# Softmax normalisation moved to GpSimd, ahead of the probability transposes, in a hand-synchronised cross-attention kernel

A Trainium2 kernel in raw Bass, reviewed for correctness before it was run.

## The reference

~~~python
import numpy as np
import jax
import jax.numpy as jnp
def _softmax(x, axis=-1):
    return jax.nn.softmax(x, axis=axis)
def _gelu(x):
    return jax.nn.gelu(x, approximate=True)
def _silu(x):
    return jax.nn.silu(x)
def _sigmoid(x):
    return jax.nn.sigmoid(x)
def _layernorm(x, axis=-1, eps=1e-05):
    m = jnp.mean(x, axis=axis, keepdims=True)
    v = jnp.var(x, axis=axis, keepdims=True)
    return (x - m) / jnp.sqrt(v + eps)
def _scatter_add(tgt, idx, src, axis=0):
    return tgt.at[idx].add(src)
def _segment_sum(src, seg, n):
    return jax.ops.segment_sum(src, seg, n)
kernel_name = 'mk_xattn_seq_d1_seqx_r4_582dd6'
def setup_inputs(seed: int=0):
    np.random.seed(seed)
    _w = jnp.asarray
    def _rec_inputs():
        import jax
        import jax.numpy as jnp
        _rk = jax.random.key(seed)
        x = -0.0003929 + 0.9999 * jax.random.normal(jax.random.fold_in(_rk, 1), (8, 256, 1024), jnp.float32)
        _lenS = 256 - jax.random.randint(jax.random.fold_in(_rk, 7), (8,), 0, max(1, 256 // 4) + 1, jnp.int32)
        _lenS2 = 256 - jax.random.randint(jax.random.fold_in(_rk, 8), (8,), 0, max(1, 256 // 4) + 1, jnp.int32)
        _ctx_4096P = jax.random.normal(jax.random.fold_in(_rk, 11), (8, 16, 1024), jnp.float32)
        _ctx_4096c = jax.random.dirichlet(jax.random.fold_in(_rk, 511), 0.3 * jnp.ones((16,), jnp.float32), (8, 256))
        _ctx_4096t = jnp.einsum('bsk,bkd->bsd', _ctx_4096c, _ctx_4096P)
        _ctx_4096t = _ctx_4096t * jax.lax.rsqrt(jnp.mean(jnp.square(_ctx_4096t)) + 1e-12) * 0.953939
        ctx_4096 = 2.81802e-05 + 1.00001 * (_ctx_4096t + 0.3 * jax.random.normal(jax.random.fold_in(_rk, 611), (8, 256, 1024), jnp.float32))
        return (x, ctx_4096)
    x, ctx_4096 = _rec_inputs()
    def _L0_xattn_setup():
        import jax, jax.numpy as jnp
        import numpy as np
        H = 1024
        NH = 32
        NKV = 8
        HD = H // NH
        R = 16
        SCALING = 32.0 / 16.0
        def _lora_linear(x, W, A, B):
            return x @ W + SCALING * (x @ A @ B)
        key = jax.random.key(seed)
        ks = jax.random.split(key, 16)
        d = {'hidden_states': jax.random.normal(ks[0], (4, 256, H), jnp.float32), 'traces': jax.random.normal(ks[1], (4, 256, H), jnp.float32), 'Wq': jax.random.normal(ks[2], (H, H), jnp.float32) * 0.02, 'Aq': jax.random.normal(ks[3], (H, R), jnp.float32) * 0.02, 'Bq': jax.random.normal(ks[4], (R, H), jnp.float32) * 0.02, 'Wk': jax.random.normal(ks[5], (H, NKV * HD), jnp.float32) * 0.02, 'Ak': jax.random.normal(ks[6], (H, R), jnp.float32) * 0.02, 'Bk': jax.random.normal(ks[7], (R, NKV * HD), jnp.float32) * 0.02, 'Wv': jax.random.normal(ks[8], (H, NKV * HD), jnp.float32) * 0.02, 'Av': jax.random.normal(ks[9], (H, R), jnp.float32) * 0.02, 'Bv': jax.random.normal(ks[10], (R, NKV * HD), jnp.float32) * 0.02, 'Wo': jax.random.normal(ks[11], (H, H), jnp.float32) * 0.02, 'Ao': jax.random.normal(ks[12], (H, R), jnp.float32) * 0.02, 'Bo': jax.random.normal(ks[13], (R, H), jnp.float32) * 0.02}
        return d
    _L0_xattn_all = _L0_xattn_setup()
    _L0_xattn_in = {k: v for k, v in _L0_xattn_all.items() if k in ('Wq', 'Aq', 'Bq', 'Wk', 'Ak', 'Bk', 'Wv', 'Av', 'Bv', 'Wo', 'Ao', 'Bo')}
    del _L0_xattn_all
    return {'x': x, 'ctx_4096': ctx_4096, 'L0_xattn_Wq': _L0_xattn_in['Wq'], 'L0_xattn_Aq': _L0_xattn_in['Aq'], 'L0_xattn_Bq': _L0_xattn_in['Bq'], 'L0_xattn_Wk': _L0_xattn_in['Wk'], 'L0_xattn_Ak': _L0_xattn_in['Ak'], 'L0_xattn_Bk': _L0_xattn_in['Bk'], 'L0_xattn_Wv': _L0_xattn_in['Wv'], 'L0_xattn_Av': _L0_xattn_in['Av'], 'L0_xattn_Bv': _L0_xattn_in['Bv'], 'L0_xattn_Wo': _L0_xattn_in['Wo'], 'L0_xattn_Ao': _L0_xattn_in['Ao'], 'L0_xattn_Bo': _L0_xattn_in['Bo']}
def reference(x, ctx_4096, L0_xattn_Wq, L0_xattn_Aq, L0_xattn_Bq, L0_xattn_Wk, L0_xattn_Ak, L0_xattn_Bk, L0_xattn_Wv, L0_xattn_Av, L0_xattn_Bv, L0_xattn_Wo, L0_xattn_Ao, L0_xattn_Bo):
    import jax
    import jax.numpy as jnp
    def _L0_xattn_ref(hidden_states, traces, Wq, Aq, Bq, Wk, Ak, Bk, Wv, Av, Bv, Wo, Ao, Bo):
        import jax, jax.numpy as jnp
        import numpy as np
        H = 1024
        NH = 32
        NKV = 8
        HD = H // NH
        R = 16
        SCALING = 32.0 / 16.0
        def _lora_linear(x, W, A, B):
            return x @ W + SCALING * (x @ A @ B)
        bsz, q_len, _ = hidden_states.shape
        t_len = traces.shape[1]
        groups = NH // NKV
        q = _lora_linear(hidden_states, Wq, Aq, Bq).reshape(bsz, q_len, NH, HD)
        q = jnp.transpose(q, (0, 2, 1, 3))
        k = _lora_linear(traces, Wk, Ak, Bk).reshape(bsz, t_len, NKV, HD)
        v = _lora_linear(traces, Wv, Av, Bv).reshape(bsz, t_len, NKV, HD)
        k = jnp.transpose(k, (0, 2, 1, 3))
        v = jnp.transpose(v, (0, 2, 1, 3))
        k = jnp.repeat(k, groups, axis=1)
        v = jnp.repeat(v, groups, axis=1)
        scores = jnp.einsum('bhqd,bhtd->bhqt', q, k) / jnp.sqrt(jnp.asarray(HD, q.dtype))
        attn = jax.nn.softmax(scores, axis=-1)
        context = jnp.einsum('bhqt,bhtd->bhqd', attn, v)
        context = jnp.transpose(context, (0, 2, 1, 3)).reshape(bsz, q_len, H)
        out = _lora_linear(context, Wo, Ao, Bo)
        return hidden_states + out
    x = _L0_xattn_ref(x, ctx_4096, L0_xattn_Wq, L0_xattn_Aq, L0_xattn_Bq, L0_xattn_Wk, L0_xattn_Ak, L0_xattn_Bk, L0_xattn_Wv, L0_xattn_Av, L0_xattn_Bv, L0_xattn_Wo, L0_xattn_Ao, L0_xattn_Bo)
    return x
_drawn_inputs = setup_inputs
def setup_inputs(seed=0):
    import zlib
    import numpy as np
    out = dict(_drawn_inputs(seed))
    spreads = {}
    factors = {'L0_xattn_Aq': 8.0, 'L0_xattn_Bq': 8.0, 'L0_xattn_Ak': 8.0, 'L0_xattn_Bk': 8.0}
    for name, (base, spread) in spreads.items():
        noise = np.random.default_rng([zlib.crc32(name.encode()), seed]).standard_normal(out[name].shape)
        drawn = base * np.exp(spread * noise) if base else spread * noise
        out[name] = jnp.asarray(drawn.astype(out[name].dtype))
    for name, factor in factors.items():
        out[name] = (out[name] * factor).astype(out[name].dtype)
    return out
~~~

## The kernel before

This version passed the check below.

Parts that the change does not touch are left out, as marked.

~~~python
from contextlib import ExitStack
import concourse.bass as bass
from concourse import mybir
P = 128
NB = 8
S = 256
D = 1024
KT = D // P
HD = 32
NG = 8
GH = 4
KV = NG * HD
R = 4
LORA_SCALE = 2.0
SCORE_SCALE = float(HD) ** -0.5
SLOTS = 4 * NG
AHEAD = 4
FIRST = 3
GROUP_MM = 3 * KT
FILL = 9
DMA = 16
F32 = mybir.dt.float32
F32R = mybir.dt.float32r
ALU = mybir.AluOpType
ACT = mybir.ActivationFunctionType
AXIS = mybir.AxisListType.X
PROLOGUE = [("k", 0, 0), ("k", 1, 0), ("v", 0, 0), ("q", 0, 0), ("q", 1, 0), ("q", 2, 0),
            ("q", 3, 0), ("v", 1, 0)]
PRO_Q = 3
BODY = [("q", 4, 0), ("q", 5, 0), ("k", 0, 1), ("q", 6, 0), ("q", 7, 0), ("k", 1, 1),
        ("q", 0, 1), ("q", 1, 1), ("q", 2, 1), ("q", 3, 1), ("v", 0, 1), ("v", 1, 1)]
LAST = [g for g in BODY if g[2] == 0]
PRO = len(PROLOGUE)
PER = len(BODY)
SPLITS_PER = sum(g[0] != "v" for g in BODY)
SPLITS_PRO = sum(g[0] != "v" for g in PROLOGUE)
assert PER * GROUP_MM == SLOTS * FILL
FOLD_KV, FOLD_Q, FOLD_O = 0, KT, 3 * KT
FOLDS = 5 * KT
W_RING = 6
def xattn(nc, xt, ct, xn, wq, wkv, wo, a4, b4kv, b4q, b4o, out):
    with ExitStack() as ctx:
        def sb(name, shape, dt):
            return ctx.enter_context(nc.sbuf_tensor(name, shape, dt))
        def sem(name):
            return ctx.enter_context(nc.semaphore(name))
        w_hl = [sb("w_hi", [P, KT, D], F32R), sb("w_lo", [P, KT, D], F32R)]
        wkv_hl = [sb("wkv_hi", [P, KT, 2 * KV], F32R), sb("wkv_lo", [P, KT, 2 * KV], F32R)]
        x_hl = [sb("x_hi", [P, KT, S], F32R), sb("x_lo", [P, KT, S], F32R)]
        c_hl = [sb("c_hi", [P, KT, S], F32R), sb("c_lo", [P, KT, S], F32R)]
        raw = sb("raw", [P, 4, 2 * S], F32)
        q_stage = sb("q_stage", [P, 2, 2, S], F32R)
        k_stage = sb("k_stage", [P, 2, 2, S], F32R)
        q_stack = sb("q_stack", [P, 2, GH, S], F32R)
        k_stack = sb("k_stack", [P, NG, S], F32R)
        v_sb = sb("v_sb", [P, 2, KV], F32)
        probs = sb("probs", [P, 4, 2, S], F32)
        probs_t = sb("probs_t", [P, 2, 2, GH, S], F32)
        neg_max = sb("neg_max", [P, 4, 2], F32)
        sums = sb("sums", [P, 2, 2, GH], F32)
        rsums = sb("rsums", [P, 2, GH], F32)
        spread = sb("spread", [P, 2, 2, P], F32)
        rrow = sb("rrow", [P, S], F32)
        ctx_stage = sb("ctx_stage", [P, 2, S], F32)
        ident = sb("ident", [P, P], F32)
        half_ident = sb("half_ident", [P, P], F32)
        lora = sb("lora", [P, 2, D], F32R)
        w_sum = sb("w_sum", [P, 2, 512], F32)
        probs_flat = probs[:].rearrange("p a b c -> p (a b c)")
        pt_flat = probs_t[:].rearrange("p a b c d -> p (a b c d)")
        lora_kv_a = q_stack[:].rearrange("p a b c -> p (a b c)")
        lora_kv_b = k_stack[:].rearrange("p a b -> p (a b)")
        w_raw = [pt_flat[:, 512 * i:512 * (i + 1)] for i in range(W_RING)]
        w_raw_o = [raw[:, i, :] for i in range(4)]
        b_kv_raw = pt_flat[:, 3072:3584]
        lora_stack = [(probs_flat[:, 0:2 * D], b_kv_raw, lora_kv_a[:, 0:2 * D],
                       lora_kv_b[:, 0:2 * KV], 3)] + [
            (probs_flat[:, 0:D], probs_flat[:, D:2 * D], lora[:, 0, :], lora[:, 1, :], 2)] * 2
        ctx_raw = [pt_flat[:, 2048 * i:2048 * (i + 1)].rearrange("p (g n) -> p g n", g=NG)
                   for i in (1, 0)]
        o_parts = (c_hl, x_hl)
        x_rows = [probs_flat[:, D * i:D * (i + 1)] for i in range(2)]
        out_rows = [raw[:, 2 * i:2 * i + 2, :].rearrange("p a b -> p (a b)") for i in range(2)]
        banks = ctx.enter_context(nc.psum_tensor("banks", [P, 8, 512], F32))
# ... lines 85 to 87 left out
        q_dram = nc.dram_tensor("q_parts", [4, 2, P, S], F32, kind="Internal").ap()
        k_dram = nc.dram_tensor("k_parts", [2, 2, P, S], F32, kind="Internal").ap()
        ctx_dram = nc.dram_tensor("context", [NB, NG, P, S], F32, kind="Internal").ap()
# ... lines 91 to 114 left out
        w_lo_pool = sem("w_lo_pool")
        c_hi_done = sem("c_hi_done")
        c_ready = sem("c_ready")
        x_hi_done = sem("x_hi_done")
        x_ready = sem("x_ready")
        proj_mm = sem("proj_mm")
        proj_hi = sem("proj_hi")
        proj_out = sem("proj_out")
        scores_mm = sem("scores_mm")
        max_done = sem("max_done")
        exp_done = sem("exp_done")
        turned = sem("turned")
        pt_dve = sem("pt_dve")
        pt_act = sem("pt_act")
        rsum_done = sem("rsum_done")
        spread_done = sem("spread_done")
        ctx_mm = sem("ctx_mm")
        rrow_done = sem("rrow_done")
        ctx_done = sem("ctx_done")
        o_hi_done = sem("o_hi_done")
        o_ready = sem("o_ready")
        o_mm = sem("o_mm")
        o_out = sem("o_out")
        block = ctx.enter_context(nc.Block())
        def split_number(i, n):
            return n * SPLITS_PER + (SPLITS_PRO + sum(g[0] != "v" for g in BODY[:i]))
        def end_slot(i):
            return FIRST + (GROUP_MM * (i + 1) - 1) // FILL
        def chunk(s):
            return s // 4 % NG, s // 2 % 2, s % 2
        def fold_tile(f):
            return divmod(f - FOLD_Q, 2) if f < FOLD_O else ((f - FOLD_O) % KT, (f - FOLD_O) // KT)
        def w_raw_of(f):
            return w_raw[f % W_RING] if f < FOLD_O else w_raw_o[f % 4]
        def stack_ready(engine, n):
            engine.wait_ge(lora_ready, n + 1)
            engine.wait_ge(lora_b_ready, 2 * n + 2)
        def w_landed(f):
            if f < FOLD_O:
                return w_in[f % W_RING], DMA * (f // W_RING + 1)
            return wo_in[f % 4], DMA * ((f - FOLD_O) // 4 + 1)
# ... lines 156 to 161 left out
        def lows_done(engine, f):
            engine.wait_ge(w_lo_dve, min(f, FOLD_O - 1) // 2 + 1)
            if sums_to(f):
                engine.wait_ge(w_lo_pool, sums_to(f))
        def fold_bank(f):
            return score_bank[f % 4] if f < FOLD_O else proj_bank[f % 2]
        def w_piece(f, part):
# ... lines 169 to 171 left out
            return w_hl[part][:, kt, 512 * half:512 * (half + 1)]
        def fold_chunks(s):
            early = (15, 16, 18, 19, 21, 22, 24, 25)
            if s in early:
# ... lines 176 to 184 left out
        def _(sp):
# ... lines 186 to 204 left out
            def stack_q(g, fills_of_stage, scores_before):
# ... lines 206 to 208 left out
                for r, part in enumerate((0, 1, 0)):
                    sp.dma_start(q_stack[HD * r:HD * (r + 1), g % 2].bitcast(F32),
                                 q_dram[g % 4, part].rearrange("(c p) n -> p c n", c=GH)).then_inc(q_stacked[g % 2], DMA)
            def load_ctx(v, i):
                sp.dma_start(ctx_raw[i], ctx_dram[v].rearrange("g p n -> p g n")).then_inc(ctx_in[i], DMA)
# ... lines 214 to 242 left out
            for j in range(4):
                wait(c_ready, j + 1)
                load_inputs(xt, 0, j)
            for f in range(FOLD_Q + 4, FOLD_Q + W_RING):
# ... lines 247 to 263 left out
            def body(b, last):
# ... lines 265 to 269 left out
                def store_ctx(g):
                    wait(ctx_done, unit0 + (g + 1))
                    sp.dma_start(ctx_dram[b, g], ctx_stage[:, g % 2]).then_inc(ctx_stored[g % 2], DMA)
                def send(i):
                    kind, g, _ = BODY[i] if not last else LAST[i]
# ... lines 275 to 279 left out
                for j in range(4):
                    wait(x_ready, b * 4 + (j + 1))
                    if not last:
                        load_inputs(ct, b + 1, j)
# ... lines 284 to 293 left out
                for j in range(4):
                    wait(c_ready, b * 4 + (j + 5))
                    if not last:
                        load_inputs(xt, b + 1, j)
# ... lines 298 to 306 left out
                if last:
                    send(pos["q", 7, 0])
                    for g, loads in ((3, 2), (None, 2), (4, 1), (5, 3), (6, 2), (7, 2)):
# ... lines 310 to 315 left out
                        if g == 6:
                            wait(ctx_mm, NB * NG - 1)
                            for i in range(2):
                                wait(ctx_stored[i], DMA * (1 + 2 * NG // 2))
                            load_ctx(1, 1)
                    return
# ... lines 322 to 340 left out
            def load_rows(v, h):
                sp.dma_start(x_rows[h], xn[v, P * h:P * (h + 1), :]).then_inc(rows_in[h], DMA)
            wait(turned, NB * SLOTS)
            for h in range(2):
                load_rows(0, h)
            wait(ctx_mm, NB * NG)
            load_ctx(2, 0)
            for i in range(2):
                wait(ctx_stored[i], DMA * (1 + NB * NG // 2))
            def out_batch(v, i, more_ctx, more_rows):
                if more_ctx:
# ... lines 352 to 363 left out
            for h in range(2):
                wait(out_stored[h], DMA * (NB + 1))
        @block.gpsimd
        def _(pool):
            for i, (tile, value) in enumerate(((half_ident, 0.5), (ident, 1.0))):
                nc.gpsimd.memset(tile[:], 0.0).then_inc(ident_zero, 1)
                pool.wait_ge(ident_zero, i + 1)
                nc.gpsimd.affine_select(out=tile[:], in_=tile[:], compare_op=ALU.not_equal, fill=value,
                                        base=0, pattern=[[-1, P]],
                                        channel_multiplier=1).then_inc(ident_ready, 1)
            def low(parts, j, hi_done, ready, count):
                cols = [t[:, 2 * j:2 * j + 2, :].rearrange("p a b -> p (a b)") for t in parts]
                pool.wait_ge(hi_done, count)
                nc.gpsimd.tensor_tensor(cols[1], raw[:, j, :], cols[0], ALU.subtract).then_inc(ready, 1)
            def w_low(f):
                pool.wait_ge(w_hi_done, f + 1)
                nc.gpsimd.tensor_tensor(w_piece(f, 1), sum_of(f), w_piece(f, 0),
                                        ALU.subtract).then_inc(w_lo_pool, 1)
            def stack_b_lows(n, before, count):
                pool.wait_ge(lora_hi, n + 1)
                pool.wait_ge(before, count)
                _, b_raw, _, b_dst, _ = lora_stack[n]
                for i, rows in enumerate((slice(32, 64), slice(96, 128))):
                    nc.gpsimd.tensor_tensor(b_dst[rows], b_raw[rows], b_dst[rows],
                                            ALU.subtract).then_inc(lora_b_ready, 1)
                    pool.wait_ge(lora_b_ready, 2 * n + i + 1)
            stack_b_lows(0, ident_ready, 2)
            for j in range(4):
                low(c_hl, j, c_hi_done, c_ready, j + 1)
            for f in range(1, FOLD_Q, 2):
                w_low(f)
            stack_b_lows(1, w_lo_pool, sums_to(FOLD_Q - 1))
            for j in range(4):
                low(x_hl, j, x_hi_done, x_ready, j + 1)
            for f in range(FOLD_Q + 1, FOLD_O, 2):
                w_low(f)
            stack_b_lows(2, w_lo_pool, sums_to(FOLD_O - 1))
            with pool.Fori(1, NB) as b:
                for j in range(4):
                    low(c_hl, j, c_hi_done, c_ready, b * 4 + (j + 1))
                for j in range(4):
                    low(x_hl, j, x_hi_done, x_ready, b * 4 + (j + 1))
            for j in range(4):
                low(c_hl, j, c_hi_done, c_ready, NB * 4 + (j + 1))
            for f in range(FOLD_O, FOLDS):
                w_low(f)
        @block.scalar
        def _(act):
            def high(parts, j, done, fills):
                act.wait_ge(raw_in[j], fills * DMA)
                nc.scalar.activation(parts[0][:, 2 * j:2 * j + 2, :].rearrange("p a b -> p (a b)"),
                                     raw[:, j, :], ACT.Copy).then_inc(done, 1)
            def w_high(f):
                if pe_adds(f):
                    act.wait_ge(fold_mm, f + 1)
                    nc.scalar.activation(w_piece(f, 0), fold_bank(f), ACT.Copy,
                                         scale=LORA_SCALE).then_inc(w_hi_done, 1)
                else:
                    act.wait_ge(w_summed, sums_to(f))
                    nc.scalar.activation(w_piece(f, 0), sum_of(f), ACT.Copy).then_inc(w_hi_done, 1)
            def proj_high(kind, i, bank, group_id, stored):
                act.wait_ge(proj_mm, group_id + 1)
                if kind == "q":
                    if stored is not None:
                        act.wait_ge(q_stored[i % 2], stored)
                    nc.scalar.activation(q_stage[:, i % 2, 0, :], proj_bank[bank][:, 0:S],
                                         ACT.Copy).then_inc(proj_hi, 1)
                else:
                    if stored is not None:
                        act.wait_ge(k_stored[i], stored)
                    nc.scalar.activation(k_stage[:, i, 0, :], proj_bank[bank][:, 0:S],
                                         ACT.Copy, scale=-SCORE_SCALE).then_inc(proj_hi, 1)
            def exps(m, c):
                act.wait_ge(max_done, m + 1)
                for h in range(2):
                    last = nc.scalar.activation(
                        probs[:, c, h, :], score_bank[c][:, S * h:S * (h + 1)], ACT.Exp,
                        bias=neg_max[:, c, h:h + 1], scale=-1.0, accum_out=sum_at(m, c, h))
                last.then_inc(exp_done, 1)
            parity = [0]
            def sum_at(m, c, h):
                return sums[:, parity[0], c // 2, 2 * (c % 2) + h:2 * (c % 2) + h + 1]
            def build_stack(n):
                a_raw, _, a_dst, _, loads = lora_stack[n]
                half = a_raw.shape[1] // 2
                act.wait_ge(lora_in[n], DMA * loads)
                if n == 2:
                    act.wait_ge(fold_mm, FOLD_O)
                nc.scalar.activation(a_dst[:, half:], a_raw[:, half:], ACT.Copy).then_inc(lora_hi_act, 1)
            build_stack(0)
            for j in range(4):
                high(c_hl, j, c_hi_done, 1)
            for f in range(FOLD_O):
                if f == FOLD_Q:
                    build_stack(1)
                    for m in range(2):
                        proj_high("k", m, m, m, None)
                    for j in range(4):
                        high(x_hl, j, x_hi_done, 2)
                w_high(f)
            for g in range(4):
                if g == 2:
                    build_stack(2)
                proj_high("q", g, (g + PRO_Q) % 2, g + PRO_Q, DMA if g >= 2 else None)
            stack_ready(act, 2)
            for m in range(4):
                parity[0] = 0
                exps(m, m)
            def slot(b, s, last, prologue=False):
                n = b * SLOTS
                g, qh, hp = chunk(s)
                unit = s // 4
                c = s % 4
                if c == 3:
                    act.wait_ge(turned, n + (s + 1))
                    copy_turned(nc.scalar.activation, unit, c).then_inc(pt_act, 1)
                if not prologue and c == 1 and s >= 5:
                    act.wait_ge(ctx_mm, b * NG + unit)
                    nc.scalar.activation(rrow[:], turn_bank[(5 * unit + 1) % 2][:, S:2 * S],
                                         ACT.Copy).then_inc(rrow_done, 1)
                groups = [] if prologue else (LAST if last else BODY)
                for i, (kind, gi, nxt) in enumerate(groups):
                    if end_slot(i) + 1 == s and kind != "v":
                        fills = b * 4 + (4 * nxt + gi // 2) if kind == "q" else b + 1
                        proj_high(kind, gi, i % 2, b * PER + (PRO + i), fills * DMA)
                if not (last and s + AHEAD >= SLOTS):
                    parity[0] = (unit + 1) % 2
                    act.wait_ge(turned, n + (s + 1))
                    if c == 0 and not (prologue and s == 0):
                        act.wait_ge(rsum_done, b * NG + unit)
                    exps(n + (s + AHEAD), c)
                if last:
                    for f in fold_chunks(s):
                        w_high(f)
                if not prologue and s in (5, 6):
                    for j in (2 * (s - 5), 2 * (s - 5) + 1):
                        act.wait_ge(proj_mm, b * PER + PRO)
                        high(c_hl, j, c_hi_done, b * 2 + 3)
                if not prologue and not last and s in (16, 17):
                    for j in (2 * (s - 16), 2 * (s - 16) + 1):
                        act.wait_ge(proj_mm, b * PER + (PRO + BODY.index(("q", 7, 0)) + 1))
                        high(x_hl, j, x_hi_done, b * 2 + 4)
            for s in range(FIRST):
                slot(0, s, False, True)
            with act.Fori(0, NB - 1) as b:
                for s in range(FIRST, FIRST + SLOTS):
                    slot(b, s, False)
            for s in range(FIRST, SLOTS + 2):
                slot(NB - 1, s, True)
            def o_high(i, fills):
                act.wait_ge(ctx_in[i], fills * DMA)
                nc.scalar.activation(o_parts[i][0][:], ctx_raw[i], ACT.Copy).then_inc(o_hi_done, 1)
            o_high(1, 1)
            with act.Fori(1, NB // 2) as pair:
                for i in range(2):
                    act.wait_ge(o_mm, pair * 8 + (4 * i - 4))
                    o_high(i, pair + i)
        @block.vector
        def _(dve):
            def build_stack(n):
                a_raw, b_raw, a_dst, b_dst, loads = lora_stack[n]
                half = a_raw.shape[1] // 2
                dve.wait_ge(lora_in[n], DMA * loads)
                if n == 2:
                    dve.wait_ge(fold_mm, FOLD_O)
                nc.vector.tensor_copy(b_dst, b_raw).then_inc(lora_hi, 1)
                nc.vector.tensor_copy(a_dst[:, 0:half], a_raw[:, 0:half]).then_inc(lora_hi_a, 1)
                dve.wait_ge(lora_hi_a, n + 1)
                dve.wait_ge(lora_hi_act, n + 1)
                nc.vector.tensor_tensor(a_dst[64:128], a_raw[64:128], a_dst[64:128],
                                        ALU.subtract).then_inc(lora_ready, 1)
            def w_total(f):
                dve.wait_ge(fold_mm, f + 1)
                dve.wait_ge(*w_landed(f))
                if sums_to(f) > 2:
                    dve.wait_ge(w_lo_pool, sums_to(f) - 2)
                nc.vector.scalar_tensor_tensor(
                    out=sum_of(f), in0=fold_bank(f), scalar=LORA_SCALE, in1=w_raw_of(f),
                    op0=ALU.mult, op1=ALU.add).then_inc(w_summed, 1)
            def w_low(f):
                dve.wait_ge(w_hi_done, f + 1)
                nc.vector.scalar_tensor_tensor(
                    out=w_piece(f, 1), in0=fold_bank(f), scalar=LORA_SCALE, in1=w_piece(f, 0),
                    op0=ALU.mult, op1=ALU.subtract).then_inc(w_lo_dve, 1)
            def proj_low(kind, i, bank, group_id, splits, ctxs):
                src = proj_bank[bank][:, 0:S]
                if kind == "v":
                    dve.wait_ge(proj_mm, group_id + 1)
                    if ctxs is not None:
                        dve.wait_ge(ctx_mm, ctxs)
                    nc.vector.tensor_copy(v_sb[:, i, :], src).then_inc(proj_out, 1)
                elif kind == "k":
                    dve.wait_ge(proj_hi, splits)
                    nc.vector.scalar_tensor_tensor(
                        out=k_stage[:, i, 1, :], in0=src, scalar=-SCORE_SCALE, in1=k_stage[:, i, 0, :],
                        op0=ALU.mult, op1=ALU.subtract).then_inc(proj_out, 1)
                else:
                    dve.wait_ge(proj_hi, splits)
                    nc.vector.tensor_tensor(q_stage[:, i % 2, 1, :], src, q_stage[:, i % 2, 0, :],
                                            ALU.subtract).then_inc(proj_out, 1)
            def row_max(m, c):
                dve.wait_ge(scores_mm, m + 1)
                nc.vector.tensor_reduce(out=neg_max[:, c, :],
                                        in_=score_bank[c].rearrange("p (h t) -> p h t", h=2),
                                        axis=AXIS, op=ALU.min).then_inc(max_done, 1)
            build_stack(0)
            for f in range(0, FOLD_O, 2):
                if f == FOLD_Q:
                    build_stack(1)
                    for m in range(2):
                        proj_low("k", m, m, m, m + 1, None)
                w_total(f + 1)
                w_low(f)
                if f == FOLD_Q:
                    proj_low("v", 0, 0, PRO_Q - 1, None, None)
            for g in range(4):
                if g == 2:
                    build_stack(2)
                proj_low("q", g, (g + PRO_Q) % 2, g + PRO_Q, 3 + g, None)
            for m in range(4):
                row_max(m, m)
            def slot(b, s, last, prologue=False):
                n = b * SLOTS
                unit, c = s // 4, s % 4
                if c == 1 and not prologue:
                    u = unit - 1
                    dve.wait_ge(rrow_done, b * NG + (u + 1))
                    dve.wait_ge(ctx_stored[u % 2], b * (4 * DMA) + DMA * (u // 2 + 1))
                    nc.vector.tensor_tensor(ctx_stage[:, u % 2, :], turn_bank[(5 * unit + 1) % 2][:, 0:S],
                                            rrow[:], ALU.mult).then_inc(ctx_done, 1)
                if c != 3 and not (last and s >= SLOTS):
                    dve.wait_ge(turned, n + (s + 1))
                    copy_turned(nc.vector.tensor_copy, unit, c).then_inc(pt_dve, 1)
                if not (last and s + AHEAD >= SLOTS):
                    row_max(n + (s + AHEAD), c)
                if prologue:
                    return
                if c == 3:
                    dve.wait_ge(exp_done, n + (s + 1))
                    nc.vector.reciprocal(rsums[:], sums[:, unit % 2]).then_inc(rsum_done, 1)
                    dve.wait_ge(rsum_done, b * NG + (unit + 1))
                    for qh in range(2):
                        last_op = nc.vector.tensor_copy(
                            spread[:, unit % 2, qh].rearrange("p (h d) -> p h d", h=GH),
                            rsums[:, qh, :].unsqueeze(2).broadcast_to([P, GH, HD]))
                    last_op.then_inc(spread_done, 1)
                if s == FIRST:
                    proj_low("v", 1, 1, b * PER + (PRO - 1), None, None)
                if last:
                    for f in fold_chunks(s):
                        w_total(f)
                for i, (kind, gi, nxt) in enumerate(LAST if last else BODY):
                    if end_slot(i) + 1 == s:
                        proj_low(kind, gi, i % 2, b * PER + (PRO + i),
                                 split_number(i + 1, b) if kind != "v" and not last else
                                 b * SPLITS_PER + (SPLITS_PRO + i + 1),
                                 b * NG + NG)
            for s in range(FIRST):
                slot(0, s, False, True)
            with dve.Fori(0, NB - 1) as b:
                for s in range(FIRST, FIRST + SLOTS):
                    slot(b, s, False)
            for s in range(FIRST, SLOTS + 2):
                slot(NB - 1, s, True)
            for h in range(2):
                dve.sem_inc(out_stored[h], DMA)
            def o_low(i, count):
                dve.wait_ge(o_hi_done, count)
                nc.vector.tensor_tensor(o_parts[i][1][:], ctx_raw[i], o_parts[i][0][:],
                                        ALU.subtract).then_inc(o_ready, 1)
            def rows_out(v, i):
                for h in range(2):
                    dve.wait_ge(rows_in[h], v * DMA + DMA)
                    dve.wait_ge(out_stored[h], v * DMA + DMA)
                    for half in range(2):
                        dve.wait_ge(o_mm, v * 4 + ((1, 3), (3, 4))[h][half])
                        cols = slice(512 * half, 512 * (half + 1))
                        nc.vector.tensor_tensor(out_rows[h][:, cols], banks[:, 4 * i + 2 * h + half, :],
# ... lines 642 to 650 left out
        def _(pe):
            def fold_mms(f):
# ... lines 653 to 673 left out
                last.then_inc(fold_mm, 1)
            def group_step(kind, i, bank, k):
                kt, product = divmod(k, 3)
                w_part, t_part = ((0, 0), (0, 1), (1, 0))[product]
# ... lines 678 to 687 left out
            def inputs_ready(kind, i, k, batches):
                if i == 0 and kind in "qk" and k % 6 == 0:
                    pe.wait_ge(x_ready if kind == "q" else c_ready, batches * 4 + (k // 6 + 1))
            def scores(m, g, c):
                qh, hp = c // 2, c % 2
                for h in range(2):
                    head = 2 * hp + h
                    last = nc.tensor.matmul(
                        score_bank[c][:, S * h:S * (h + 1)],
                        q_stack[0:3 * HD, g % 2, head, P * qh:P * (qh + 1)],
                        k_stack[0:3 * HD, g, :], start=True, stop=True)
                last.then_inc(scores_mm, 1)
            def stacks_ready(b, g):
                pe.wait_ge(q_stacked[g % 2], b * (12 * DMA) + 3 * DMA * (g // 2 + 1))
                if g % 4 == 0:
                    pe.wait_ge(k_stacked[g // 4], b * (3 * DMA) + 3 * DMA)
            def turn(unit, c):
                bank = turn_of(unit, c)
                for t in range(2):
                    for h in range(2):
                        last = nc.tensor.transpose(bank[:, P * (2 * t + h):P * (2 * t + h + 1)],
                                                   probs[:, c, h, P * t:P * (t + 1)], ident[:])
                last.then_inc(turned, 1)
            def context(unit):
                bank = turn_bank[(5 * unit + 6) % 2]
                for qh in range(2):
                    nc.tensor.transpose(bank[:, S + P * qh:S + P * (qh + 1)], spread[:, unit % 2, qh],
                                        ident[:])
                for t in range(2):
                    for h in range(GH):
                        last = nc.tensor.matmul(
                            bank[HD * h:HD * (h + 1), 0:S],
                            v_sb[:, t, HD * (unit % NG):HD * (unit % NG + 1)],
                            probs_t[:, unit % 2, t, h, :], start=(t == 0), stop=(t == 1),
                            tile_position=(0, HD * h))
                last.then_inc(ctx_mm, 1)
            def out_step(i, qh, half, k):
                kt, product = divmod(k, 3)
                w_part, t_part = ((0, 0), (0, 1), (1, 0))[product]
                mm = nc.tensor.matmul(
                    banks[:, 4 * i + 2 * qh + half, :], o_parts[i][t_part][:, kt, P * qh:P * (qh + 1)],
                    w_hl[w_part][:, kt, 512 * half:512 * (half + 1)],
                    start=(k == 0), stop=(k == GROUP_MM - 1))
# ... lines 731 to 736 left out
            for j, (kind, i, _) in enumerate(PROLOGUE):
                if j == PRO_Q:
                    stack_ready(pe, 1)
                    for f in range(FOLD_Q, FOLD_O):
                        fold_mms(f)
                if j >= 2:
                    pe.wait_ge(proj_out, j - 1)
                for k in range(GROUP_MM):
                    inputs_ready(kind, i, k, 0)
                    if j == 0 and k % 3 == 0:
                        lows_done(pe, k // 3)
                    if j == PRO_Q and k % 3 == 0:
                        lows_done(pe, FOLD_Q + 2 * (k // 3) + 1)
                    group_step(kind, i, j % 2, k)
            pe.wait_ge(ident_ready, 2)
            for m in range(4):
                if m == 0:
                    stacks_ready(0, 0)
                scores(m, 0, m)
            def slot(b, s, last, prologue=False):
                n = b * SLOTS
                unit, c = s // 4, s % 4
                if s < SLOTS or not last:
                    pe.wait_ge(exp_done, n + (s + 1))
                    if c == 0 and not prologue:
                        pe.wait_ge(pt_dve, b * (3 * NG) + 3 * unit)
                    if c in (1, 3):
                        pe.wait_ge(pt_dve, b * (3 * NG) + (3 * unit + (c + 1) // 2))
                    if c == 2 and not prologue:
                        pe.wait_ge(ctx_done, b * NG + unit)
                    turn(unit, c)
                if not (last and s + AHEAD >= SLOTS):
                    nxt = (s + AHEAD) // 4
                    if c == 0:
                        if nxt < NG:
                            stacks_ready(b, nxt)
                        else:
                            stacks_ready(b + 1, nxt % NG)
                    scores(n + (s + AHEAD), nxt % NG, c)
                if prologue:
                    return
                groups = LAST if last else BODY
                for k in range(FILL * (s - FIRST), FILL * (s - FIRST + 1)):
                    j, step = divmod(k, GROUP_MM)
                    if j >= len(groups):
                        break
                    kind, i, nx = groups[j]
                    if step == 0:
                        pe.wait_ge(proj_out, b * PER + (PRO + j - 1))
                    if nx:
                        inputs_ready(kind, i, step, b + 1)
                    group_step(kind, i, j % 2, step)
                if c == 0:
                    u = unit - 1
                    pe.wait_ge(pt_act, b * NG + (u + 1))
                    pe.wait_ge(pt_dve, b * (3 * NG) + 3 * (u + 1))
                    pe.wait_ge(spread_done, b * NG + (u + 1))
                    if u == 0:
                        pe.wait_ge(proj_out, b * PER + PRO)
                    context(u)
                if last:
                    chunks = fold_chunks(s)
                    if s < 28:
                        for f in chunks:
                            if f == FOLD_O:
                                pe.wait_ge(proj_out, b * PER + (PRO + len(LAST)))
                            fold_mms(f)
                    elif s < SLOTS:
                        qh = (s - 28) // 2
                        if s == 28:
                            pe.wait_ge(c_ready, 4 * NB + 4)
                            lows_done(pe, FOLD_O + KT - 1)
                        if s == 30:
                            pe.wait_ge(exp_done, n + 31)
                        for k in range(GROUP_MM // 2):
                            if k % 6 == 0:
# ... lines 813 to 825 left out
            def out_batch(v, i, first):
                pe.wait_ge(o_ready, v)
                for qh in range(2):
                    for half in range(2):
                        if not first:
                            pe.wait_ge(o_out, v * 4 + (2 * qh + half - 7))
                        for k in range(GROUP_MM):
                            out_step(i, qh, half, k)
            pe.wait_ge(ctx_done, NB * NG)
            out_batch(1, 1, True)
            with pe.Fori(1, NB // 2) as pair:
                for i in range(2):
                    out_batch(pair * 2 + i, i, False)
def kernel(**inputs):
# ... lines 840 to 866 left out
    args = [nc.dram_tensor(n, a.shape, mybir.dt.from_np(a.dtype), kind="ExternalInput").ap()
            for n, a in arrays.items()]
    out = nc.dram_tensor("out", (NB, S, D), F32, kind="ExternalOutput").ap()
# ... lines 870 to 873 left out
~~~

## The change

The kernel used to apply the softmax denominators after the context matmul, spreading the reciprocals, transposing them on the PE, copying them out with ScalarE and multiplying on VectorE. Now VectorE takes the reciprocal of each score chunk's two row sums, and the otherwise lightly loaded GpSimd engine scales that chunk of `probs` in place, `NORM_AHEAD` = 2 slots before the PE transposes it. The PE waits on `norm_done` instead of `exp_done`, and the context leaves PSUM through a plain copy. The GpSimd work on the low parts of the inputs and output weights is spread over the same slots, so that normalisation is never queued behind it for long.

~~~diff
--- before.py
+++ after.py
@@ -14,8 +14,9 @@
 LORA_SCALE = 2.0
 SCORE_SCALE = float(HD) ** -0.5
 SLOTS = 4 * NG
 AHEAD = 4
+NORM_AHEAD = 2
 FIRST = 3
 GROUP_MM = 3 * KT
 FILL = 9
 DMA = 16
@@ -56,12 +57,10 @@
         v_sb = sb("v_sb", [P, 2, KV], F32)
         probs = sb("probs", [P, 4, 2, S], F32)
         probs_t = sb("probs_t", [P, 2, 2, GH, S], F32)
         neg_max = sb("neg_max", [P, 4, 2], F32)
-        sums = sb("sums", [P, 2, 2, GH], F32)
-        rsums = sb("rsums", [P, 2, GH], F32)
-        spread = sb("spread", [P, 2, 2, P], F32)
-        rrow = sb("rrow", [P, S], F32)
+        sums = sb("sums", [P, 4, 2], F32)
+        rsums = sb("rsums", [P, 4, 2], F32)
         ctx_stage = sb("ctx_stage", [P, 2, S], F32)
         ident = sb("ident", [P, P], F32)
         half_ident = sb("half_ident", [P, P], F32)
         lora = sb("lora", [P, 2, D], F32R)
@@ -126,11 +125,10 @@
         turned = sem("turned")
         pt_dve = sem("pt_dve")
         pt_act = sem("pt_act")
         rsum_done = sem("rsum_done")
-        spread_done = sem("spread_done")
+        norm_done = sem("norm_done")
         ctx_mm = sem("ctx_mm")
-        rrow_done = sem("rrow_done")
         ctx_done = sem("ctx_done")
         o_hi_done = sem("o_hi_done")
         o_ready = sem("o_ready")
         o_mm = sem("o_mm")
@@ -397,17 +395,32 @@
                 low(x_hl, j, x_hi_done, x_ready, j + 1)
             for f in range(FOLD_Q + 1, FOLD_O, 2):
                 w_low(f)
             stack_b_lows(2, w_lo_pool, sums_to(FOLD_O - 1))
-            with pool.Fori(1, NB) as b:
-                for j in range(4):
-                    low(c_hl, j, c_hi_done, c_ready, b * 4 + (j + 1))
-                for j in range(4):
-                    low(x_hl, j, x_hi_done, x_ready, b * 4 + (j + 1))
-            for j in range(4):
-                low(c_hl, j, c_hi_done, c_ready, NB * 4 + (j + 1))
-            for f in range(FOLD_O, FOLDS):
-                w_low(f)
+            def normalize(m, c):
+                pool.wait_ge(rsum_done, m + 1)
+                nc.gpsimd.tensor_tensor(probs[:, c], probs[:, c],
+                                        rsums[:, c, :].unsqueeze(2).broadcast_to([P, 2, S]),
+                                        ALU.mult).then_inc(norm_done, 1)
+            def slot(b, s, last):
+                if not (last and s + NORM_AHEAD >= SLOTS):
+                    normalize(b * SLOTS + (s + NORM_AHEAD), (s + NORM_AHEAD) % 4)
+                if 6 <= s < 10:
+                    j = s - 6
+                    low(c_hl, j, c_hi_done, c_ready, b * 4 + (j + 5))
+                if 17 <= s < 21 and not last:
+                    j = s - 17
+                    low(x_hl, j, x_hi_done, x_ready, b * 4 + (j + 5))
+                if last:
+                    for f in fold_chunks(s):
+                        w_low(f)
+            for m in range(FIRST + NORM_AHEAD):
+                normalize(m, m % 4)
+            with pool.Fori(0, NB - 1) as b:
+                for s in range(FIRST, FIRST + SLOTS):
+                    slot(b, s, False)
+            for s in range(FIRST, SLOTS):
+                slot(NB - 1, s, True)
         @block.scalar
         def _(act):
             def high(parts, j, done, fills):
                 act.wait_ge(raw_in[j], fills * DMA)
@@ -437,13 +450,10 @@
                 act.wait_ge(max_done, m + 1)
                 for h in range(2):
                     last = nc.scalar.activation(
                         probs[:, c, h, :], score_bank[c][:, S * h:S * (h + 1)], ACT.Exp,
-                        bias=neg_max[:, c, h:h + 1], scale=-1.0, accum_out=sum_at(m, c, h))
+                        bias=neg_max[:, c, h:h + 1], scale=-1.0, accum_out=sums[:, c, h:h + 1])
                 last.then_inc(exp_done, 1)
-            parity = [0]
-            def sum_at(m, c, h):
-                return sums[:, parity[0], c // 2, 2 * (c % 2) + h:2 * (c % 2) + h + 1]
             def build_stack(n):
                 a_raw, _, a_dst, _, loads = lora_stack[n]
                 half = a_raw.shape[1] // 2
                 act.wait_ge(lora_in[n], DMA * loads)
@@ -466,9 +476,8 @@
                     build_stack(2)
                 proj_high("q", g, (g + PRO_Q) % 2, g + PRO_Q, DMA if g >= 2 else None)
             stack_ready(act, 2)
             for m in range(4):
-                parity[0] = 0
                 exps(m, m)
             def slot(b, s, last, prologue=False):
                 n = b * SLOTS
                 g, qh, hp = chunk(s)
@@ -476,22 +485,15 @@
                 c = s % 4
                 if c == 3:
                     act.wait_ge(turned, n + (s + 1))
                     copy_turned(nc.scalar.activation, unit, c).then_inc(pt_act, 1)
-                if not prologue and c == 1 and s >= 5:
-                    act.wait_ge(ctx_mm, b * NG + unit)
-                    nc.scalar.activation(rrow[:], turn_bank[(5 * unit + 1) % 2][:, S:2 * S],
-                                         ACT.Copy).then_inc(rrow_done, 1)
                 groups = [] if prologue else (LAST if last else BODY)
                 for i, (kind, gi, nxt) in enumerate(groups):
                     if end_slot(i) + 1 == s and kind != "v":
                         fills = b * 4 + (4 * nxt + gi // 2) if kind == "q" else b + 1
                         proj_high(kind, gi, i % 2, b * PER + (PRO + i), fills * DMA)
                 if not (last and s + AHEAD >= SLOTS):
-                    parity[0] = (unit + 1) % 2
                     act.wait_ge(turned, n + (s + 1))
-                    if c == 0 and not (prologue and s == 0):
-                        act.wait_ge(rsum_done, b * NG + unit)
                     exps(n + (s + AHEAD), c)
                 if last:
                     for f in fold_chunks(s):
                         w_high(f)
@@ -579,35 +581,33 @@
             for g in range(4):
                 if g == 2:
                     build_stack(2)
                 proj_low("q", g, (g + PRO_Q) % 2, g + PRO_Q, 3 + g, None)
+            def reciprocal(m, c):
+                dve.wait_ge(exp_done, m + 1)
+                nc.vector.reciprocal(rsums[:, c, :], sums[:, c, :]).then_inc(rsum_done, 1)
             for m in range(4):
                 row_max(m, m)
+            for m in range(NORM_AHEAD):
+                reciprocal(m, m)
             def slot(b, s, last, prologue=False):
                 n = b * SLOTS
                 unit, c = s // 4, s % 4
                 if c == 1 and not prologue:
                     u = unit - 1
-                    dve.wait_ge(rrow_done, b * NG + (u + 1))
+                    dve.wait_ge(ctx_mm, b * NG + (u + 1))
                     dve.wait_ge(ctx_stored[u % 2], b * (4 * DMA) + DMA * (u // 2 + 1))
-                    nc.vector.tensor_tensor(ctx_stage[:, u % 2, :], turn_bank[(5 * unit + 1) % 2][:, 0:S],
-                                            rrow[:], ALU.mult).then_inc(ctx_done, 1)
+                    nc.vector.tensor_copy(ctx_stage[:, u % 2, :],
+                                          turn_bank[(5 * unit + 1) % 2][:, 0:S]).then_inc(ctx_done, 1)
                 if c != 3 and not (last and s >= SLOTS):
                     dve.wait_ge(turned, n + (s + 1))
                     copy_turned(nc.vector.tensor_copy, unit, c).then_inc(pt_dve, 1)
                 if not (last and s + AHEAD >= SLOTS):
                     row_max(n + (s + AHEAD), c)
+                if not (last and s + NORM_AHEAD >= SLOTS):
+                    reciprocal(n + (s + NORM_AHEAD), (s + NORM_AHEAD) % 4)
                 if prologue:
                     return
-                if c == 3:
-                    dve.wait_ge(exp_done, n + (s + 1))
-                    nc.vector.reciprocal(rsums[:], sums[:, unit % 2]).then_inc(rsum_done, 1)
-                    dve.wait_ge(rsum_done, b * NG + (unit + 1))
-                    for qh in range(2):
-                        last_op = nc.vector.tensor_copy(
-                            spread[:, unit % 2, qh].rearrange("p (h d) -> p h d", h=GH),
-                            rsums[:, qh, :].unsqueeze(2).broadcast_to([P, GH, HD]))
-                    last_op.then_inc(spread_done, 1)
                 if s == FIRST:
                     proj_low("v", 1, 1, b * PER + (PRO - 1), None, None)
                 if last:
                     for f in fold_chunks(s):
@@ -709,11 +709,8 @@
                                                    probs[:, c, h, P * t:P * (t + 1)], ident[:])
                 last.then_inc(turned, 1)
             def context(unit):
                 bank = turn_bank[(5 * unit + 6) % 2]
-                for qh in range(2):
-                    nc.tensor.transpose(bank[:, S + P * qh:S + P * (qh + 1)], spread[:, unit % 2, qh],
-                                        ident[:])
                 for t in range(2):
                     for h in range(GH):
                         last = nc.tensor.matmul(
                             bank[HD * h:HD * (h + 1), 0:S],
@@ -756,9 +753,9 @@
             def slot(b, s, last, prologue=False):
                 n = b * SLOTS
                 unit, c = s // 4, s % 4
                 if s < SLOTS or not last:
-                    pe.wait_ge(exp_done, n + (s + 1))
+                    pe.wait_ge(norm_done, n + (s + 1))
                     if c == 0 and not prologue:
                         pe.wait_ge(pt_dve, b * (3 * NG) + 3 * unit)
                     if c in (1, 3):
                         pe.wait_ge(pt_dve, b * (3 * NG) + (3 * unit + (c + 1) // 2))
@@ -789,9 +786,8 @@
                 if c == 0:
                     u = unit - 1
                     pe.wait_ge(pt_act, b * NG + (u + 1))
                     pe.wait_ge(pt_dve, b * (3 * NG) + 3 * (u + 1))
-                    pe.wait_ge(spread_done, b * NG + (u + 1))
                     if u == 0:
                         pe.wait_ge(proj_out, b * PER + PRO)
                     context(u)
                 if last:
~~~

## The check

The check is the build for the chip, then a run in the instruction-level simulator with its race detector on. The run must end, and the outputs must be finite and agree with the reference within bounds. The ways it can end:

A. it passes
B. a data race: two accesses to the same memory (SBUF, PSUM or DRAM) that nothing orders, a PSUM bank conflict among them
C. a semaphore race: a wait that different increments can meet, or an increment or clear that is not ordered with a wait and can change what the wait sees
D. deadlock or hang: instructions wait on each other for ever, whether the build finds the cycle, the simulator stops, or the run times out
E. NaN or inf turns up in an output or on the way
F. wrong values: finite, but they differ from the reference by more than the check allows
G. a read of memory that was never written or still holds another tile's data, or an access out of bounds
H. the build refuses the kernel: no space, an operand or instruction that the hardware rules do not allow, or a check of the builder such as low-precision accumulation
I. the chip stops the program with an error

## The review, before the run

**Counts.** Chunk m = 32b + s.
- VectorE takes reciprocals for m = 0, 1, then 2–4 in the prologue slots. Slots 3–34 of each loop trip give 32b+5 to 32b+36, and the last batch stops at s = 29. That makes 256, each once and in order.
- GpSimd normalises m = 0–4 (`range(FIRST + NORM_AHEAD)`) and then follows the same sequence, also 256.
- The PE's `norm_done, n + (s + 1)` therefore names exactly chunk n+s. `rsum_done` and `norm_done` have one incrementing engine each.

**`probs[:, c]`.** ACT writes it, GpSimd rewrites it and the PE reads it.
- The chain is exp_done(m) → reciprocal → rsum_done → normalize → norm_done → turn → turned.
- ACT reuses the slot for m+4 only after `act.wait_ge(turned, n + (s + 1))`. Every handover is ordered transitively.

**`sums` and `rsums`.** They have four slots indexed by c.
- The exp of m+4 overwrites `sums[:, c]` after turned(m), which lies behind reciprocal(m). The removed `rsum_done` wait on ACT is therefore not missed.
- Reciprocal m+4 overwrites `rsums[:, c]` after exp_done(m+4), which lies behind norm_done(m).

**Score banks and `neg_max`.** The PE used `exp_done` to free `score_bank[c]`. `norm_done` implies it. `row_max` for m+4 follows the scores for m+4, so `neg_max` is safe too. The explicit `exp_done, n + 31` at s = 30 remains.

**Turn banks.** The uses alternate 5u, 5u+1 and so on.
- VectorE now waits `ctx_mm` directly, and its copy gives `ctx_done`, which the PE awaits at c == 2 before reusing that bank.
- The ACT read of columns S:2S is gone along with the transposes that wrote them. For the context, only columns 0:S are read.
- The context matmuls keep `start=(t == 0)`, one quadrant per head, so the written bits are unaffected.

**Reuse of `probs_t`.** ACT no longer waits `ctx_mm`. Its c == 3 copy follows a turn that the PE issues after context(unit-1), so the old reader is done.

**Low parts.** c counts `b * 4 + (j + 5)` for b = 0–7 equal the old ones, including 33–36 at the end. x counts run for b = 0–6, as before.
- For `w_low`, the eight `early` slots cover one half. The PE's `elif s < SLOTS` branch covers slots 28–31. Sixteen folds thus fit inside GpSimd's range 3–31.

**Deadlock.** GpSimd now does its work strictly in slot order, so this was worked through.
- PE slot s needs GpSimd slot s-2, then VectorE slot s-2, then ACT slot s-4.
- c: ACT makes the high parts in slots 5 and 6, and GpSimd the lows in slots 6–9. The PE needs them from k = 48, 54, 60 and 66, that is slots 8, 9, 9 and 10. The tightest is j = 3: GpSimd slot 9 needs reciprocal n+11 in VectorE slot 9. That needs PE slot 9's turn and scores, which precede PE slot 10.
- x: highs come in slots 16 and 17, lows in 17–20, and the PE needs them in 19, 19, 20 and 21. `q7` finishes in slot 16, so ACT is released.
- Last batch: GpSimd slot s waits on ACT, VectorE and PE work of slot s. The PE needs what follows only at slot s+3. `w_total` waits for the low two folds back, from an earlier slot.
- Start-up: reciprocals 0 and 1 precede VectorE's slot 0, so the PE's slots 0 and 1 can start. Slots 2–4 follow from VectorE slots 0–2.

**Least trusted place.** SP waits `c_ready, b * 4 + (j + 5)` in order, and j = 3 now arrives around slot 9 instead of about 7. If the stack for query group 3, needed at PE slot 8, were queued behind that wait, there would be a cycle. Those lines are not shown. The stack is available after slot 3, so the natural order places it earlier.

**Shapes and numerics.** `probs[:, c]` is [P, 2, S] and `rsums` broadcasts per head along S. Everything is fp32 in SBUF, so GpSimd touches no PSUM. Row sums are at least 1, because the row maximum is subtracted. Scaling query rows before the transpose is algebraically the old result.

A 86%, B 3%, C 1%, D 6%, E 0.5%, F 2%, G 0.5%, H 1%, I 0%.

Forecast: A

## The result

The version passed the check.

## Why

The version passed. The ordering below is read from the printed lines; no run shown removes one of them, so the slips named are reasoned and not run.

**The handover of `probs[:, c]`.** The old kernel had one writer per chunk before the transpose, and this one has two. Four engine steps are chained: ACT's `exp_done`, then `dve.wait_ge(exp_done, m + 1)`, then `pool.wait_ge(rsum_done, m + 1)`, then `pe.wait_ge(norm_done, n + (s + 1))`. ACT closes the ring with `act.wait_ge(turned, n + (s + 1))` before it overwrites the slot. Had the PE kept its `exp_done` wait, its transposes could have read `probs` while GpSimd rewrote it in place.

**Removed waits.** ACT used to wait on `rsum_done` before it reused `sums`. That wait is now implied, because `turned` for chunk m lies behind its `norm_done`, and so behind its reciprocal. The new layout `sums[:, c, h:h + 1]` fits this: the sums live in the same four slots as `probs`. `rsums` was also given four slots. A single `rsums` slot would have let VectorE's next reciprocal overwrite values that GpSimd was still reading.

**Counts.** Both engines cover chunks 0–4 before the loop, 32b+5 to 32b+36 on each of seven trips, and the remaining 27 in the last batch. The total is 5 + 224 + 27 = 256. Each semaphore has one incrementing engine working in chunk order, so each value names one chunk.

**Slot order on GpSimd.** Before, GpSimd could run the low parts as soon as the high parts arrived. Now each one in the slots stands behind a `normalize`. The c lows sit in slots 6–9, and the PE's `inputs_ready` asks for them in slots 8, 9, 9 and 10. The x lows sit in slots 17–20 and are needed in 19, 19, 20 and 21.

Moving the c lows two slots later would close a cycle.
- In code order the PE's fill of slot 9 (k = 60) comes before its slot 10 turn. That fill would wait for low j = 2, then placed in GpSimd slot 10.
- GpSimd slot 10 first normalises chunk n+12, whose reciprocal stands in VectorE slot 10 after a wait for `turned, n + 11`.
- The PE gives that value only in slot 10, after the fill it is stuck in.

**The lead of two.** In VectorE's slot s the reciprocal stands, unless c is 3, after the copy that waits for `turned` of the same slot. With `NORM_AHEAD = 0` the PE would wait at slot 0 for a normalised chunk whose reciprocal waits for that very turn. With 2, the reciprocals of chunks 0 and 1 stand before VectorE's slot 0.

**PSUM and numbers.** Nothing reads columns S:2S for the denominators any more, so dropping the transposes there leaves no unwritten read. Each head's context group still opens with `start=(t == 0)` in its own quadrant. `bias=neg_max` puts a 1 in every row sum, so the reciprocal stays finite. Scaling a query's row before the context matmul is algebraically the same as scaling its result.

**Not settled.** Most of the SP stream, `turn_of` and most of the body of `fold_chunks` are left out. The pass shows that no cycle closes there and that the fold counts suit GpSimd's slots 3–31, but not with how much margin. No time was shown, so whether the change is faster is open.

## On a chip

A simulator pass does not show the chip's accuracy or speed. The Trainium skill's "ScalarE: Activation LUTs" gives measured `exp` errors up to 165 ULP, and its "GPSIMD Engine Reference" puts two-input elementwise work at about 2.6 cycles per element and names contention over SBUF with VectorE instructions in a 2-port perf mode or with two SBUF inputs. How the bounds and the slot timing fare on a chip is shown by nothing here.

## The review in hindsight

The forecast was right. The deciding step was to place all engines on one slot axis: "PE slot s needs GpSimd slot s-2, then VectorE slot s-2, then ACT slot s-4". Then it set the low parts against the PE's needs, down to the tightest of the c parts: "The tightest is j = 3: GpSimd slot 9 needs reciprocal n+11 in VectorE slot 9." That turned a vague fear of deadlock into a comparison of slot numbers.

It also replaced the deleted waits on `rsum_done` and `ctx_mm` in ACT and on `exp_done` in the PE by chains of waits that remain, instead of trusting the deletion. `rsum_done` on ACT is the clearest case.

One step is firmer than its ground. The statement that the eight `early` slots "cover one half" and that slots 28–31 hold the rest was written as fact, though most of the body of `fold_chunks` is not printed. The point needed that no fold falls after slot 31, where GpSimd's last loop ends while ACT and VectorE run to 33. The pass confirms the total, not that layout. The SP order behind `c_ready` was handled better: it was named as unseen and given a small chance.

## What to carry to other kernels

When a step moves to another engine inside a hand-synchronised pipeline, redo the handover ring of every buffer it touches. For each deleted wait, name the remaining chain that still implies it, or show that the access it guarded is gone. If an engine that ran freely now works in a fixed slot order, list the slot where each of its results is made and the slot where it is needed, and look at where the waits stand within a slot. For every buffer in the new chain, check how far its writer can run ahead of its reader against its number of slots; here `sums` and `rsums` have the four slots of `probs`.
